# A change to a kernel

A Trainium2 kernel in raw Bass for eight cores. Each change is traced through the code before it is run; then its result is given, and at the end why.

## The inputs

From the reference program:

~~~python
kernel_name = 'mk_conv_preact_d2_conv_nchw32_56c3dd'
_drawn_inputs = setup_inputs
def setup_inputs(seed: int = 0):
    np.random.seed(seed)
    _w = jnp.asarray
    def _rec_inputs():
        import jax
        import jax.numpy as jnp
        _gk = jax.random.key(seed)
        x = 1.508e-05 + 1 * jax.random.normal(jax.random.fold_in(_gk, 1), (8, 32, 512, 512), jnp.float32)
        return x
    x = _rec_inputs()
    def _L0_conv_setup():
        import jax, jax.numpy as jnp
        import numpy as np
        LEVELS = 3
        def _wavelet_pyramid(x, levels=LEVELS):
            B, C, H, W = x.shape
            k1 = jnp.array([0.25, 0.5, 0.25], dtype=x.dtype)
            K = jnp.outer(k1, k1)[None, None]
            result = x
            for level in range(levels):
                sh, sw = (H // 2 ** level, W // 2 ** level)
                if min(sh, sw) <= 2:
                    break
                temp = result[:, :, :sh, :sw].reshape(B * C, 1, sh, sw)
                approx = jax.lax.conv_general_dilated(temp, K, window_strides=(1, 1), padding='SAME', dimension_numbers=('NCHW', 'OIHW', 'NCHW'))
                down = approx[:, :, ::2, ::2][:, :, :sh // 2, :sw // 2]
                result = result.at[:, :, :sh // 2, :sw // 2].set(down.reshape(B, C, sh // 2, sw // 2))
            return result
        key = jax.random.key(seed)
        x = jax.random.normal(key, (8, 32, 512, 512), dtype=jnp.float32)
        return {'x': x}
    _L0_conv_all = _L0_conv_setup()
    _L0_conv_in = {k: v for k, v in _L0_conv_all.items() if k in ()}
    del _L0_conv_all
    def _L1_conv_setup():
        import jax, jax.numpy as jnp
        import numpy as np
        B, C_IN, H, W = (16, 32, 256, 256)
        C_OUT, KH, KW = (32, 3, 3)
        STRIDE = (1, 1)
        PADDING = (1, 1)
        key = jax.random.key(seed)
        kx, kw = jax.random.split(key)
        x = jax.random.normal(kx, (B, C_IN, H, W), dtype=jnp.float32)
        fan_in = C_IN * KH * KW
        bound = float(np.sqrt(6.0 / fan_in))
        weight = jax.random.uniform(kw, (C_OUT, C_IN, KH, KW), dtype=jnp.float32, minval=-bound, maxval=bound)
        bias = jnp.zeros((C_OUT,), dtype=jnp.float32)
        return {'x': x, 'weight': weight, 'bias': bias}
    _L1_conv_all = _L1_conv_setup()
    _L1_conv_in = {k: v for k, v in _L1_conv_all.items() if k in ('weight', 'bias', )}
    del _L1_conv_all
    return {
        "x": x,
        "L1_conv_weight": _L1_conv_in["weight"],
        "L1_conv_bias": _L1_conv_in["bias"],
    }
def setup_inputs(seed=0):
    import zlib
    import numpy as np
    out = dict(_drawn_inputs(seed))
    spreads = {'L1_conv_bias': (0.0, 0.1)}
    factors = {}
    for name, (base, spread) in spreads.items():
        noise = np.random.default_rng([zlib.crc32(name.encode()), seed]).standard_normal(out[name].shape)
        drawn = base * np.exp(spread * noise) if base else spread * noise
        out[name] = jnp.asarray(drawn.astype(out[name].dtype))
    for name, factor in factors.items():
        out[name] = (out[name] * factor).astype(out[name].dtype)
    return out
~~~

## The kernel

This version passes the check below. Parts that the changes do not touch are left out, as marked.

~~~python
from contextlib import ExitStack
import numpy as np
import concourse.bass as bass
from concourse import mybir
from concourse.bass_utils import run_bass_kernel_spmd
ALU = mybir.AluOpType
ACT = mybir.ActivationFunctionType
AX = mybir.AxisListType
F32 = mybir.dt.float32
F16 = mybir.dt.float16
BF16 = mybir.dt.bfloat16
I32 = mybir.dt.int32
P = 128
Q = 4
NB = 4
PAD = 2
EPS = 1e-5
WARMING = 16
E0 = (0.75, 0.625, 0.5625)
LEVELS = 3
RSQRT_SEED = 0x5F3759DF
NEWTON_STEPS = 3
SLOTS = 6
H_SLOTS = (4, 3, 2)
S_DATA = 64.0
T_WEIGHT = 64.0
NQ = 0.25
RING = 16
ROW_ORDER = (0, 2, 1, 3)
def channel_row(p):
    return p % (P // 2) // 2, p // (P // 2) * 2 + p % 2
def reading_order(p):
    return p // Q, p % Q
def row_parts(r):
    return slice(P // 2 * (r // 2) + r % 2, P // 2 * (r // 2) + P // 2, 2)
def matrices(C):
    p = np.arange(P)
    half = P // 2
    c, r = channel_row(p)
    to = r[None, :]
    def same_channel(ci):
        return ci[:, None] == c[None, :]
    def same_group(ci):
        return ci[:, None] // 2 == c[None, :] // 2
    def blur(ci, ri):
        row = ri[:, None]
        middle = ((row == 0) & (to == 0)) | ((row == 2) & (to == 1))
        side = ((row == 1) & (to <= 1)) | ((row == 3) & (to == 1))
        carry = (row == 3) & (to == 0)
        return [(same_channel(ci) * (middle / 8 + side / 16))[:, :half], (same_channel(ci) * carry / 16)[:, :half]]
    def pick(ci):
        return p[:, None] == ci[None, :] // 2 * 2
    ca, ra = reading_order(p)
    order = same_channel(ca) & (ra[:, None] == to)
    eye = p[:, None] == p[None, :]
    centre = same_channel(c) & ((r[:, None] + to // 2 * 2) % Q - to % 2 == 1)
    first = (r == 0)[:, None]
    return np.concatenate([pick(ca), pick(c), *blur(ca, ra), order, *blur(c, r), same_group(ca), same_group(c), eye,
                           centre, first], 1).astype(np.float32)
FIRST_COLUMNS = 5 * P
def weight_rows(weight):
    C = weight.shape[1]
    rows = np.zeros((2, C, 2, 3, 2, C, 2), weight.dtype)
    for half in range(2):
        for e in range(2):
            for window in range(2):
                for s in range(2):
                    ky = (2 * half + e + 2 * window) % Q - s
                    if 0 <= ky < 3:
                        rows[half, :, e, :, window, :, s] = np.transpose(weight[:, :, ky, :], (1, 2, 0))
    return rows.reshape(P, 3, P)
def pyramid_conv(nc, x, w_rows, bias_rows, mats, out):
    C, H, W = x.shape
    assert C * Q == P and H == W
    BLOCKS = H // Q
    G = BLOCKS // NB
    GT = G // 2
    WQ = W // 2
    WX = PAD + W
    WH = W + 2 * PAD
    LW = [W >> (l + 1) for l in range(LEVELS)]
    TOP = BLOCKS // 2
    HALF = P // 2
    GN = float(2 * H * W)
    STEPS1, STEPS2 = G // 2, G // 4
    PART_BLOCKS = TOP // 8
    PART_ORDER = (4, 5, 6, 2, 7, 0, 3, 1)
    PARTS = len(PART_ORDER)
    WRAP = SLOTS
    ORDER = [*range(G - WRAP, G), *range(G - WRAP)]
    FIRST_BLOCK = NB * ORDER[0]
    def slot(n):
        return (G - WRAP + n) % SLOTS
    with ExitStack() as ctx:
        def sb(name, shape, dt=F32):
            return ctx.enter_context(nc.sbuf_tensor(name, shape, dt))
        def sem(name):
            return ctx.enter_context(nc.semaphore(name))
        xs = sb("xs", [P, SLOTS, NB, WX])
        x_top = sb("x_top", [P, TOP, PAD + WQ])
        pyr = sb("pyr", [P, TOP, PAD + WQ])
        work = sb("work", [P, 3 * NB * W])
        hs = sb("hs", [P, H_SLOTS[1] * NB * LW[1] + H_SLOTS[2] * NB * LW[2]])
        matrix = sb("matrix", [P, mats.shape[1]])
        w_raw = sb("w_raw", [P, 3, P])
        w_high = sb("w_high", [P, 3, P], F16)
        w_low = sb("w_low", [P, 3, P], F16)
        sum_stats = sb("sum_stats", [P, 3 * G])
        square_stats = sb("square_stats", [P, G + GT])
        joined_sums = sb("joined_sums", [P, 2, PARTS])
        small = sb("small", [P, 64])
        first_x = sb("first_x", [C, 2])
        bound_row = sb("bound_row", [2, 4])
        pads = sb("pads", [P, 2], F16)
        sums = ctx.enter_context(nc.psum_tensor("sums", [P, 8, W], F32))
        pick_read_w, pick_w, blur_read_w, order_w, blur_later_w, same_read_w, same_w, eye, centre = (
            matrix[:, P * i:P * i + P] for i in range(9))
        first_row = matrix[:, 9 * P:9 * P + 1]
        h1_size = H_SLOTS[1] * NB * LW[1]
        h_rings = [work[:, 0:2 * NB * W].rearrange("p (b w) -> p b w", w=LW[0]),
                   hs[:, 0:h1_size].rearrange("p (b w) -> p b w", w=LW[1]),
                   hs[:, h1_size:].rearrange("p (b w) -> p b w", w=LW[2])]
        unused_squares = work[:, 2 * NB * W:].bitcast(BF16).rearrange("p (s b w) -> p s b w", s=2, w=W)
        late = work[:, 2 * NB * W:]
        w_sum, w_all, ones2 = late[:, 0:P], late[:, P:4 * P].rearrange("p (k m) -> p k m", m=P), late[0:2, 4 * P:5 * P]
        def h_rows(l, i):
            at = NB * (i % H_SLOTS[l])
            return h_rings[l][:, at:at + NB, :]
        def blur_sums(l, i):
            bank = (i % 2, 4 + i % 2, 6)[l]
            return sums[:, bank, 0:2 * LW[l]].rearrange("p (b w) -> p b w", w=LW[l])
        def level_out(l, i):
            return pyr[:, 2 * i:2 * i + 2, PAD:PAD + LW[l]]
        ordered = sums[:, 2:4, :]
        shifts_read, shifts = sums[:, 7, 0:2], sums[:, 7, 2:4]
        totals = sums[:, 7, 8:12]
        totals2 = sums[:, 7, 16:18]
        bias_sums = sums[:, 7, 32:34]
        spread = sums[:, 7, 64:66]
        bound_rows = sums[0:2, 7, P:2 * P]
        ring_size = RING * WH // 2
        x_top_flat = x_top[:].rearrange("p b w -> p (b w)")
        high_a, low_a, high_b, low_b = (
            x_top_flat[:, ring_size * i:ring_size * (i + 1)].bitcast(F16).rearrange("p (b w) -> p b w", w=WH)
            for i in (2, 3, 1, 0))
        rings_a, rings_b = (high_a, low_a), (high_b, low_b)
        ends = hs[:, 0:4 * WH // 2].bitcast(F16).rearrange("p (k w) -> p k w", w=WH)
        above_b, seam_b = (ends[:, 0, :], ends[:, 1, :]), (ends[:, 2, :], ends[:, 3, :])
        COLS = slice(PAD, PAD + W)
        def out_tile(j):
            i = j % 3
            return work[:, i * NB * W:(i + 1) * NB * W].rearrange("p (b w) -> p b w", w=W)
        first_in = sem("first_in")
        taps_in = sem("taps_in")
        matrices_in = sem("matrices_in")
        weights_in = sem("weights_in")
        biases_in = sem("biases_in")
        xs_zeroed = sem("xs_zeroed")
        top_zeroed = sem("top_zeroed")
        xs_in = [sem(f"xs_in{s}") for s in range(SLOTS)]
        raw_in = [sem(f"raw_in{s}") for s in range(SLOTS)]
        top_ordered = sem("top_ordered")
        top_kept = sem("top_kept")
        shift_picked = sem("shift_picked")
        shift_ready = sem("shift_ready")
        dve = sem("dve")
        pool = sem("pool")
        squared = sem("squared")
        h_ready = [sem(f"h_ready{l}") for l in range(LEVELS)]
        summed = [sem(f"summed{l}") for l in range(LEVELS)]
        level_ready = [sem(f"level_ready{l}") for l in range(LEVELS)]
        part1_ready = sem("part1_ready")
        total1_ready = sem("total1_ready")
        mean1_ready = sem("mean1_ready")
        norm1_ready = sem("norm1_ready")
        scalars_ready = sem("scalars_ready")
        kappa_ready = sem("kappa_ready")
        edged = sem("edged")
        w_summed = sem("w_summed")
        ones_ready = sem("ones_ready")
        bound_ready = sem("bound_ready")
        bound_rowed = sem("bound_rowed")
        bound_max = sem("bound_max")
        bound_spread = sem("bound_spread")
        centre_ready = sem("centre_ready")
        part_joined = sem("part_joined")
        part_squared = sem("part_squared")
        scale_j_ready = sem("scale_j_ready")
# ... lines 189 to 205 left out
        def col(n, width=1):
            return small[:, n:n + width]
        shift, minus_shift, part1 = col(0), col(1), col(2, 4)
        mean, delta, delta2, var, varc, r1 = (col(6 + n) for n in range(6))
        one_r1, minus_c0, minus_rm = (col(12 + n) for n in range(3))
        scale_x, scale_j, shift_z = (col(15 + n) for n in range(3))
        kappa, bound = col(18), col(18, 2)
        gain, out_scale, w_gain_c = (col(20 + n) for n in range(3))
        quarter, about_shift, about_mean, lost, outside = (col(23 + n) for n in range(5))
        rest, part2, total2 = col(28, 2), col(30, 2), col(32, 2)
        minus_mean2, varc2, r2, pad_z, out_bias, w_gain = (col(34 + n) for n in range(6))
        mean_r2, bound2 = col(40, 2), col(42, 2)
        seed, half, root, power, bound1, biases = (col(44 + n) for n in range(6))
        edge, row_edge, corner = col(50, LEVELS), col(53, LEVELS), col(56)
        LAST_LEFT, BLURRED_LEFT, BLURRED, LAST_COLUMN = 0, GT, 2 * GT, 2 * GT + G
        SQUARED_LEFT, SQUARED = 0, GT
        def read_group(queue, g):
            for b in range(NB):
                row = Q * (NB * g + b)
                queue.dma_start(xs[:, g % SLOTS, b, PAD:], x[:, row:row + Q, :]).then_inc(xs_in[g % SLOTS], 16)
        def load_group(queue, g, at, left, landed):
            for b in range(NB):
                for half in range(2):
                    row = Q * (NB * g + b) + 2 * half
                    queue.dma_start(xs[HALF * half:HALF * half + HALF, at, b, PAD + left:], x[:, row:row + 2, left:]
                                    ).then_inc(landed, 16)
        def xs_need(g):
            return xs_in[g % SLOTS], 16 * NB * (g // SLOTS + 1)
        def raw_need(n):
            return raw_in[slot(n)], 16 * 2 * NB * (n // SLOTS + 1)
        def ring_tile(rings, s):
            return [ring[:, s % RING, :] for ring in rings]
        def tile(s):
            second = seam_b if s == BLOCKS - 1 else ring_tile(rings_b, s + 1)
            return ring_tile(rings_a, s), second, (FIRST_BLOCK + s) % BLOCKS
        above_tile = (None, above_b, -1)
        batches = []
        for n in range(G):
            if n == 0:
                batches.append((n, [tile(s) for s in range(NB - 1)]))
            elif n == WRAP:
                batches.append((n, [tile(NB * n - 1), above_tile]))
                batches.append((n, [tile(s) for s in range(NB * n, NB * n + NB - 1)]))
            elif n == G - 1:
                batches.append((n, [tile(s) for s in (NB * n - 1, NB * n)]))
                batches.append((n, [tile(s) for s in (NB * n + 1, NB * n + 2)]))
                batches.append((n, [tile(BLOCKS - 1)]))
            else:
                batches.append((n, [tile(s) for s in range(NB * n - 1, NB * n + NB - 1)]))
        LAST_OF = {n: j for j, (n, _) in enumerate(batches)}
        FIRST_SPLITS = 2
        def splits_to(n):
            return FIRST_SPLITS + n
        def conv_to(n):
            return LAST_OF[n] + 1
        def stores(j):
            blocks = [b for _, _, b in batches[j][1]]
            out_rows = out.rearrange("c (b t) w -> c b t w", t=Q)
            found = []
            if blocks == [BLOCKS - 1, -1]:
                for o in range(Q - 1):
                    found.append((o, out_rows[:, BLOCKS - 1:BLOCKS, o + 1, :], slice(0, 1)))
                found.append((Q - 1, out_rows[:, 0:1, 0, :], slice(1, 2)))
                return found
            for o in ROW_ORDER:
                b = blocks[0] + (o == Q - 1)
                found.append((o, out_rows[:, b:b + len(blocks), (o + 1) % Q, :], slice(0, len(blocks))))
            return found
        stored_before = [16 * sum(len(stores(i)) for i in range(j) if i % 3 == j % 3) for j in range(len(batches) + 3)]
        block = ctx.enter_context(nc.Block())
        @block.sync
        def _(sp):
            def load_constants():
                sp.dma_start(w_raw[:], w_rows).then_inc(weights_in, 16)
                sp.dma_start(biases, bias_rows).then_inc(biases_in, 16)
                sp.dma_start(matrix[:, FIRST_COLUMNS:], mats[:, FIRST_COLUMNS:]).then_inc(matrices_in, 16)
            sp.dma_start(matrix[:, 0:FIRST_COLUMNS], mats[:, 0:FIRST_COLUMNS]).then_inc(taps_in, 16)
            for g in range(G):
                if g == G - 8:
                    load_constants()
                if g >= SLOTS:
                    sp.wait_ge(h_ready[0], g - SLOTS + 1)
                    sp.wait_ge(squared, g - SLOTS + 1)
                    sp.wait_ge(top_ordered, min(g - SLOTS + 1, GT))
                read_group(sp, g)
            for n in range(G):
                if n < SLOTS:
                    sp.wait_ge(h_ready[0], G - SLOTS + n + 1)
                    sp.wait_ge(squared, G - SLOTS + n + 1)
                else:
                    sp.wait_ge(low_ready, n - SLOTS + FIRST_SPLITS)
                load_group(sp, ORDER[n], slot(n), WQ if ORDER[n] < GT else 0, raw_in[slot(n)])
            for s in range(3):
                sp.wait_ge(out_stored[s], max(stored_before[j] for j in range(s, len(batches) + 3, 3)))
        @block.vector
        def _(v):
            steps = [0]
            def link(ins, between=None):
                steps[0] += 1
                ins.then_inc(dve, 1)
                at = steps[0]
                if between is not None:
                    between()
                v.wait_ge(dve, at)
            def mark(ins):
                steps[0] += 1
                ins.then_inc(dve, 1)
                return steps[0]
            def side_columns(src, width, dst):
                return nc.vector.tensor_tensor(dst, src[:, :, PAD - 1:PAD - 1 + 2 * width:2],
                                               src[:, :, PAD + 1:PAD + 2 * width:2], ALU.add)
            def middle_columns(src, width, dst, accum_out=None):
                return nc.vector.scalar_tensor_tensor(out=dst, in0=src[:, :, PAD:PAD + 2 * width:2], scalar=2.0, in1=dst,
                                                      op0=ALU.mult, op1=ALU.add, accum_out=accum_out)
            def level_args(l, i):
                return pyr[:, NB * i:NB * i + NB, :], LW[l], h_rows(l, i)
            def level_sides(l, i):
                v.wait_ge(level_ready[l - 1], 2 * (i + 1))
                if i >= H_SLOTS[l]:
                    v.wait_ge(summed[l], i - H_SLOTS[l] + 2)
                return side_columns(*level_args(l, i))
            def level_middles(l, i):
                return middle_columns(*level_args(l, i)).then_inc(h_ready[l], 1)
            for s in range(SLOTS):
                nc.vector.memset(xs[:, s, :, 0:PAD], 0.0)
            nc.vector.memset(pyr[:, :, 0:PAD], 0.0).then_inc(top_zeroed, 1)
            v.wait_ge(top_zeroed, 1)
# ... lines 333 to 335 left out
            for g in range(G):
                whole = xs[:, g % SLOTS]
                dst = h_rows(0, g)
                v.wait_ge(*xs_need(g))
                if g >= H_SLOTS[0]:
                    v.wait_ge(summed[0], g - H_SLOTS[0] + 2)
                at = mark(side_columns(whole, LW[0], dst))
                if g < GT:
                    nc.vector.tensor_reduce(sum_stats[:, LAST_LEFT + g:LAST_LEFT + g + 1], whole[:, :, PAD + WQ - 1],
                                            AX.X, ALU.add)
                nc.vector.tensor_reduce(sum_stats[:, LAST_COLUMN + g:LAST_COLUMN + g + 1], whole[:, :, PAD + W - 1],
# ... lines 347 to 355 left out
                blurred = sum_stats[:, BLURRED + g:BLURRED + g + 1]
                if g < GT:
                    middle_columns(whole, LW[1], dst[:, :, 0:LW[1]], sum_stats[:, BLURRED_LEFT + g:BLURRED_LEFT + g + 1])
                    middle_columns(whole[:, :, WQ:], LW[1], dst[:, :, LW[1]:], blurred).then_inc(h_ready[0], 1)
                else:
                    middle_columns(whole, LW[0], dst, blurred).then_inc(h_ready[0], 1)
                if g == G - 6:
                    v.wait_ge(weights_in, 16)
                    nc.vector.tensor_reduce(bound[:, 1:2], w_raw[:].rearrange("p k m -> p (k m)"), AX.X, ALU.max,
                                            apply_absolute_value=True)
                v.wait_ge(dve, between_at)
                if q is not None:
# ... lines 368 to 391 left out
            link(nc.vector.tensor_scalar(varc, var, 0.0, EPS, ALU.max, ALU.add))
            nc.vector.tensor_scalar(half, varc, -0.5, None, ALU.mult)
            link(nc.vector.tensor_scalar(seed.bitcast(I32), varc.bitcast(I32), 1, None, ALU.arith_shift_right))
            nc.vector.scalar_tensor_tensor(out=outside, in0=totals[:, 3:4], scalar=1 / GN, in1=lost,
                                           op0=ALU.mult, op1=ALU.subtract)
            link(nc.vector.tensor_scalar(r1.bitcast(I32), seed.bitcast(I32), -1.0, float(RSQRT_SEED), ALU.mult, ALU.add))
            for step in range(NEWTON_STEPS):
                link(nc.vector.tensor_scalar(root, r1, r1, half, ALU.mult, ALU.mult))
                link(nc.vector.scalar_tensor_tensor(out=r1, in0=root, scalar=1.5, in1=r1, op0=ALU.add, op1=ALU.mult))
            nc.vector.scalar_tensor_tensor(out=minus_rm, in0=mean, scalar=-1.0, in1=r1, op0=ALU.mult, op1=ALU.mult)
            nc.vector.tensor_scalar(one_r1, r1, 1.0, None, ALU.add).then_inc(norm1_ready, 1)
            v.wait_ge(norm1_ready, 1)
            nc.vector.scalar_tensor_tensor(out=minus_c0, in0=mean, scalar=-1.0, in1=one_r1, op0=ALU.mult, op1=ALU.mult
                                           ).then_inc(centre_ready, 1)
            def join(i):
                first = PART_BLOCKS * PART_ORDER[i]
                rows = pyr[:, first:first + PART_BLOCKS, PAD:]
                v.wait_ge(edged, 1 if first >= TOP // 2 else 2 if first >= TOP // 4 else 3)
                nc.vector.scalar_tensor_tensor(out=rows, in0=rows, scalar=r1, in1=x_top[:, first:first + PART_BLOCKS, PAD:],
                                               op0=ALU.mult, op1=ALU.add, accum_out=joined_sums[:, 0, i:i + 1]
                                               ).then_inc(part_joined, 1)
            link(level_sides(1, STEPS1 - 1))
            level_middles(1, STEPS1 - 1)
            link(level_sides(2, STEPS2 - 2))
            level_middles(2, STEPS2 - 2)
            v.wait_ge(top_kept, GT)
            join(0)
            join(1)
            link(level_sides(2, STEPS2 - 1))
            level_middles(2, STEPS2 - 1)
            v.wait_ge(bound_rowed, 1)
            v.wait_ge(matrices_in, 16)
            link(nc.vector.tensor_reduce(bound_row[:, 0:1], bound_rows, AX.X, ALU.max), lambda: join(2))
            nc.vector.tensor_scalar(bound_row[:, 2:4], eye[0:2, 0:2], bound_row[:, 0:1], None, ALU.mult
                                    ).then_inc(bound_max, 1)
            join(3)
            v.wait_ge(bound_spread, 1)
            nc.vector.tensor_copy(bound2, spread)
            v.wait_ge(kappa_ready, 1)
            link(nc.vector.reciprocal(scale_j, kappa), lambda: join(4))
            nc.vector.tensor_scalar(scale_j, scale_j, S_DATA, None, ALU.mult).then_inc(scale_j_ready, 1)
            link(nc.vector.scalar_tensor_tensor(out=bound1, in0=bound2[:, 1:2], scalar=1.0, in1=bound2[:, 0:1],
                                                op0=ALU.add, op1=ALU.mult), lambda: join(5))
            link(nc.vector.tensor_scalar(power.bitcast(I32), bound1.bitcast(I32), 23, 23,
                                         ALU.arith_shift_right, ALU.logical_shift_left), lambda: join(6))
            nc.vector.tensor_scalar(out_scale, power, 1 / (T_WEIGHT * S_DATA), None, ALU.mult).then_inc(out_scale_ready, 1)
            link(nc.vector.reciprocal(gain, power), lambda: join(7))
            link(nc.vector.tensor_scalar(w_gain_c, kappa, gain, T_WEIGHT, ALU.mult, ALU.mult))
            nc.vector.tensor_scalar(centre, centre, w_gain_c, None, ALU.mult)
            def group_parts(n):
                rows = xs[:, slot(n), :, :]
                if ORDER[n] >= GT:
                    return [(slice(0, W), rows[:, :, PAD:])]
                at = NB * ORDER[n]
                return [(slice(0, WQ), pyr[:, at:at + NB, PAD:]), (slice(WQ, W), rows[:, :, PAD + WQ:])]
            def low_part(n, first=0, last=NB):
                at = NB * n % RING
                for cols, rows in group_parts(n):
                    to = slice(PAD + cols.start, PAD + cols.stop)
                    ins = nc.vector.tensor_tensor(low_a[:, at + first:at + last, to], rows[:, first:last, :],
                                                  high_a[:, at + first:at + last, to], ALU.subtract)
                return ins.then_inc(low_ready, 1)
            def second_windows(n, part, first=0, last=NB):
# ... lines 455 to 457 left out
                if first == 0 and n in (0, WRAP):
                    to = seam_b[part] if n == 0 else above_b[part]
                    nc.vector.tensor_copy(to[0:HALF, COLS], a[0:HALF, s % RING, COLS])
                    lower = [(s + 1, s + last)]
                if first == 0 and n == WRAP:
# ... lines 463 to 473 left out
                for start, stop in runs:
                    at, to = start % RING, (start + 1) % RING
                    ins = nc.vector.tensor_copy(b[HALF:, to:to + stop - start, COLS], a[HALF:, at:at + stop - start, COLS])
                return ins
            fills = iter([])
            def fill():
                step = next(fills, None)
                if step is not None:
                    step()
# ... lines 483 to 495 left out
            def first_low(i):
                return lambda: low_part(0, 2 * i, 2 * i + 2)
            def first_high(i):
                return lambda: second_windows(0, 0, 2 * i, 2 * i + 2)
            def first_second(i):
                def windows():
                    v.wait_ge(low_ready, i + 1)
                    second_windows(0, 1, 2 * i, 2 * i + 2).then_inc(split_ready, 1)
                return windows
# ... lines 505 to 515 left out
            link(nc.vector.tensor_tensor(w_gain, r2, w_gain_c, ALU.mult))
            middle = dict(in0=w_raw[:, 1, :], scalar=w_gain, in1=centre, op0=ALU.mult, op1=ALU.add)
            nc.vector.scalar_tensor_tensor(out=w_high[:, 1, :], **middle).then_inc(weights_ready, 1)
            nc.vector.scalar_tensor_tensor(out=w_all[:, 1, :], **middle).then_inc(weights_whole, 1)
# ... lines 520 to 540 left out
        def _(g):
            steps = [0]
            def link(ins):
                steps[0] += 1
                ins.then_inc(pool, 1)
                g.wait_ge(pool, steps[0])
# ... lines 547 to 554 left out
            g.wait_ge(matrices_in, 16)
            link(nc.gpsimd.tensor_scalar(row_edge, edge, first_row, None, ALU.mult))
            link(nc.gpsimd.tensor_scalar(corner, row_edge[:, 2:3], E0[2], None, ALU.mult))
            def add_edge(to, scalar):
                return nc.gpsimd.tensor_scalar(to, to, scalar, None, ALU.add)
            level_blocks = [slice(TOP // 2, TOP), slice(TOP // 4, TOP // 2), slice(0, TOP // 4)]
            done = [(h_ready[1], STEPS1), (h_ready[2], STEPS2), (level_ready[2], STEPS2)]
# ... lines 562 to 587 left out
            for i in range(2):
                for to in (above_b[i], seam_b[i]):
                    of = pads[:, i:i + 1].broadcast_to([P, 2])
                    ins = nc.gpsimd.tensor_copy(to[:, PAD - 1:PAD + W + 1:W + 1], of)
                link(ins)
                ins = nc.gpsimd.tensor_copy(above_b[i][HALF:, COLS], pads[HALF:, i:i + 1].broadcast_to([HALF, W]))
                if i == 0:
                    link(ins)
            ins.then_inc(pads_ready, 1)
        @block.scalar
        def _(act):
            def take(l, i):
                act.wait_ge(summed[l], i + 1)
                nc.scalar.copy(level_out(l, i), blur_sums(l, i)).then_inc(level_ready[l], 1)
            act.dma_start(first_x[:], x[:, 0, 0:2]).then_inc(first_in, 16)
            act.wait_ge(shift_ready, 1)
            for g in range(G):
                act.wait_ge(*xs_need(g))
                if g >= 2:
                    act.wait_ge(squared, g - 1)
                parts = [(slice(0, W), xs[:, g % SLOTS, :, PAD:], SQUARED + g)]
                if g < GT:
                    parts = [(slice(0, WQ), xs[:, g % SLOTS, :, PAD:PAD + WQ], SQUARED_LEFT + g),
                             (slice(WQ, W), xs[:, g % SLOTS, :, PAD + WQ:], SQUARED + g)]
                for cols, src, at in parts:
                    ins = nc.scalar.activation(unused_squares[:, g % 2, :, cols], src, ACT.Square,
                                               bias=minus_shift, accum_out=square_stats[:, at:at + 1])
                ins.then_inc(squared, 1)
                if g < GT:
                    act.wait_ge(top_ordered, g + 1)
                    nc.scalar.copy(x_top[:, NB * g:NB * g + NB, PAD:],
                                   ordered.rearrange("p k (b w) -> p (k b) w", w=WQ)).then_inc(top_kept, 1)
                if g >= 1:
                    take(0, g - 1)
                if g >= 5 and g % 2 == 1:
                    take(1, (g - 5) // 2)
                if g >= 10 and g % 4 == 2:
                    take(2, (g - 10) // 4)
            take(0, G - 1)
            take(1, STEPS1 - 2)
            def group_rows(n):
                rows = xs[:, slot(n), :, :]
                if ORDER[n] >= GT:
                    return [(slice(PAD, PAD + W), rows[:, :, PAD:], scale_x)]
                at = NB * ORDER[n]
                return [(slice(PAD, PAD + WQ), pyr[:, at:at + NB, PAD:], scale_j),
                        (slice(PAD + WQ, PAD + W), rows[:, :, PAD + WQ:], scale_x)]
            def group_z(n):
                act.wait_ge(*raw_need(n))
                for _, rows, scale in group_rows(n):
                    ins = nc.scalar.activation(rows, rows, ACT.Identity, bias=shift_z, scale=scale)
                ins.then_inc(z_ready, 1)
            def group_high(n):
                act.wait_ge(z_ready, n + 1)
                at = NB * n % RING
                for cols, rows, _ in group_rows(n):
                    ins = nc.scalar.copy(high_a[:, at:at + NB, cols], rows)
                ins.then_inc(high_ready, 1)
            act.wait_ge(centre_ready, 1)
            take(1, STEPS1 - 1)
            for i in range(PARTS):
                if i == 1:
                    take(2, STEPS2 - 2)
                elif i == 2:
                    take(2, STEPS2 - 1)
                    act.wait_ge(scalars_ready, 1)
                    group_z(0)
                first = PART_BLOCKS * PART_ORDER[i]
                act.wait_ge(part_joined, i + 1)
                nc.scalar.activation(x_top[:, first:first + PART_BLOCKS, PAD:], pyr[:, first:first + PART_BLOCKS, PAD:],
                                     ACT.Square, bias=minus_c0, accum_out=joined_sums[:, 1, i:i + 1]
                                     ).then_inc(part_squared, 1)
            act.wait_ge(part_squared, PARTS)
            act.wait_ge(scale_j_ready, 1)
            group_high(0)
            group_z(1)
# ... lines 664 to 666 left out
            group_high(2)
            act.wait_ge(out_scale_ready, 1)
            act.wait_ge(bias_ready, 1)
            for j, (n, tiles) in enumerate(batches):
                act.wait_ge(conv_ready, j + 1)
                if j >= 3:
                    act.wait_ge(out_stored[j % 3], stored_before[j])
                bank = NB * (j % 2)
                count = len(tiles)
                nc.scalar.activation(out_tile(j)[:, 0:count], sums[:, bank:bank + count, :], ACT.Identity,
                                     bias=out_bias, scale=out_scale).then_inc(out_ready, 1)
                if j == LAST_OF[n] and n + 4 < G:
                    group_z(n + 4)
                act.wait_ge(out_ready, j + 1)
                for o, rows, of in stores(j):
                    act.dma_start(rows, out_tile(j)[row_parts(o), of]).then_inc(out_stored[j % 3], 16)
                if j == LAST_OF[n] and n + 3 < G:
                    group_high(n + 3)
        @block.tensor
        def _(pe):
            def blur(l, i):
                ring, to = h_rings[l], blur_sums(l, i)
                both_w = blur_read_w if l == 0 else blur_later_w
                blur_w, carry_w = both_w[:, 0:HALF], both_w[:, HALF:]
                at = NB * (i % H_SLOTS[l])
                even, odd = ring[:, at:at + NB:2, :], ring[:, at + 1:at + NB:2, :]
                nc.tensor.matmul(to[0:HALF], blur_w, even, start=True, stop=False)
                nc.tensor.matmul(to[HALF:], blur_w, odd, start=True, stop=False)
                if at:
                    nc.tensor.matmul(to[0:HALF], carry_w, ring[:, at - 1:at + 2:2, :], start=False, stop=True)
                else:
                    nc.tensor.matmul(to[0:HALF, 1:2], carry_w, ring[:, 1:2, :], start=False, stop=i == 0)
                    if i:
                        last = NB * H_SLOTS[l] - 1
                        nc.tensor.matmul(to[0:HALF, 0:1], carry_w, ring[:, last:last + 1, :], start=False, stop=True)
                return nc.tensor.matmul(to[HALF:], carry_w, even, start=False, stop=True)
            def blur_step(l, i):
                pe.wait_ge(h_ready[l], i + 1)
                banks = (2, 2, 1)[l]
                if i >= banks:
                    pe.wait_ge(level_ready[l], i - banks + 1)
                blur(l, i).then_inc(summed[l], 1)
            pe.wait_ge(taps_in, 16)
            pe.wait_ge(first_in, 16)
            nc.tensor.matmul(shifts_read, pick_read_w[0:C, :], first_x[:], start=True, stop=True)
            nc.tensor.matmul(shifts, pick_w[0:C, :], first_x[:], start=True, stop=True).then_inc(shift_picked, 1)
            for g in range(G):
                if g == G - 1:
                    pe.wait_ge(matrices_in, 16)
                    pe.wait_ge(part1_ready, 1)
                    nc.tensor.matmul(totals, same_read_w, part1, start=True, stop=True).then_inc(total1_ready, 1)
                if g < GT:
                    pe.wait_ge(*xs_need(g))
                    if g >= 1:
                        pe.wait_ge(top_kept, g)
                    for k in range(2):
                        ins = nc.tensor.matmul(ordered[:, k, :], order_w, xs[:, g % SLOTS, 2 * k:2 * k + 2, PAD:PAD + WQ],
                                               start=True, stop=True)
                    ins.then_inc(top_ordered, 1)
                blur_step(0, g)
                if g >= 4 and g % 2 == 0:
                    blur_step(1, g // 2 - 2)
                if g >= 9 and g % 4 == 1:
                    blur_step(2, (g - 9) // 4)
            blur_step(1, STEPS1 - 2)
            blur_step(1, STEPS1 - 1)
            blur_step(2, STEPS2 - 2)
            pe.wait_ge(kappa_ready, 1)
            nc.tensor.matmul(bound_rows, bound, eye, start=True, stop=True).then_inc(bound_rowed, 1)
            blur_step(2, STEPS2 - 1)
            pe.wait_ge(ones_ready, 1)
            pe.wait_ge(bound_max, 1)
            nc.tensor.matmul(spread, ones2, bound_row[:, 2:4], start=True, stop=True).then_inc(bound_spread, 1)
            pe.wait_ge(part2_ready, 1)
            nc.tensor.matmul(totals2, same_w, part2, start=True, stop=True).then_inc(total2_ready, 1)
            TAPS = [(kx, weights, part) for kx in (1, 0, 2)
                    for weights, part in ((w_high, 0), (w_low, 0), (w_high, 1))]
            def conv(j, taps, tiles):
                for kx, weights, part in taps:
                    for i in tiles:
                        for window in range(2):
                            rows = batches[j][1][i][window]
                            if rows is None:
                                continue
                            half_m = slice(HALF * window, HALF * window + HALF)
                            mm = nc.tensor.matmul(sums[half_m, NB * (j % 2) + i, :], weights[:, kx, half_m],
                                                  rows[part][:, kx + PAD - 1:kx + PAD - 1 + W],
                                                  start=(kx, weights, part) == TAPS[0],
                                                  stop=(kx, weights, part) == TAPS[-1])
                return mm
            pe.wait_ge(high_ready, 1)
            any_rows = high_a[:, 0, COLS]
            for _ in range(WARMING):
                nc.tensor.matmul(sums[:, 3, :], any_rows[:, 0:P], any_rows, start=True, stop=True)
            pe.wait_ge(w_summed, 1)
            pe.wait_ge(mean_ready, 1)
            nc.tensor.matmul(bias_sums, w_sum, mean_r2, start=True, stop=True).then_inc(bias_summed, 1)
            for j, (n, tiles) in enumerate(batches):
                every = range(len(tiles))
                if j == 0:
                    pe.wait_ge(split_ready, 1)
                    pe.wait_ge(weights_ready, 1)
                    conv(0, [tap for tap in TAPS[:3] if tap[1] is w_high], [0])
                    pe.wait_ge(weights_ready, 2)
                    conv(0, [tap for tap in TAPS[:3] if tap[1] is w_low], [0])
                    pe.wait_ge(weights_ready, 3)
                    pe.wait_ge(pads_ready, 1)
                    conv(0, [tap for tap in TAPS[3:-1] if tap[1] is w_high], [0])
                    pe.wait_ge(weights_ready, 4)
                    conv(0, [tap for tap in TAPS[3:] if tap[1] is w_low] + TAPS[-1:], [0])
                    pe.wait_ge(split_ready, 2)
                    conv(0, TAPS, every[1:]).then_inc(conv_ready, 1)
                    continue
                if j == 1:
                    pe.wait_ge(bias_ready, 1)
                else:
                    pe.wait_ge(out_ready, j - 1)
                pe.wait_ge(split_ready, splits_to(n))
                if n >= WRAP:
                    pe.wait_ge(pads_ready, 2)
                conv(j, TAPS, every).then_inc(conv_ready, 1)
    return nc
def kernel(x, L1_conv_weight, L1_conv_bias):
    x = np.ascontiguousarray(x)
    cores, C, H, W = x.shape
    shared = {
        "w_rows": weight_rows(np.asarray(L1_conv_weight)),
        "bias_rows": np.ascontiguousarray(np.asarray(L1_conv_bias)[channel_row(np.arange(P))[0]][:, None]),
        "mats": matrices(C),
    }
    in_maps = [{"x": x[core], **shared} for core in range(cores)]
    nc = bass.Bass("TRN2", target_bir_lowering=False, dynamic_dma_scratch_size=1024)
    args = {n: nc.dram_tensor(n, a.shape, mybir.dt.from_np(a.dtype), kind="ExternalInput").ap()
            for n, a in in_maps[0].items()}
    out = nc.dram_tensor("out", (C, H, W), F32, kind="ExternalOutput").ap()
    pyramid_conv(nc, args["x"], args["w_rows"], args["bias_rows"], args["mats"], out)
    r = run_bass_kernel_spmd(nc, in_maps, core_ids=list(range(cores)))
    return np.stack([m["out"] for m in r.results])
~~~

## The check

Each version is built for the chip and then run in the instruction-level simulator with its race detector on. The run must end, and the outputs must be finite and agree with the reference within bounds. A version can fail by a data race, a semaphore race, a deadlock, NaN or inf, wrong values, a read of memory that it has not written, or a refusal by the build. The simulator fills memory that was never written with NaN and refuses most reads of bytes that still belong to an earlier tile.

## Change 1, to the kernel above

~~~diff
--- before.py
+++ after.py
@@ -51,13 +51,12 @@
     def pick(ci):
         return p[:, None] == ci[None, :] // 2 * 2
     ca, ra = reading_order(p)
-    order = same_channel(ca) & (ra[:, None] == to)
     eye = p[:, None] == p[None, :]
     centre = same_channel(c) & ((r[:, None] + to // 2 * 2) % Q - to % 2 == 1)
     first = (r == 0)[:, None]
-    return np.concatenate([pick(ca), pick(c), *blur(ca, ra), order, *blur(c, r), same_group(ca), same_group(c), eye,
+    return np.concatenate([pick(ca), pick(c), *blur(ca, ra), *blur(c, r), same_group(ca), same_group(c), eye,
                            centre, first], 1).astype(np.float32)
-FIRST_COLUMNS = 5 * P
+FIRST_COLUMNS = 4 * P
 def weight_rows(weight):
     C = weight.shape[1]
     rows = np.zeros((2, C, 2, 3, 2, C, 2), weight.dtype)
@@ -113,9 +112,9 @@
         bound_row = sb("bound_row", [2, 4])
         pads = sb("pads", [P, 2], F16)
         sums = ctx.enter_context(nc.psum_tensor("sums", [P, 8, W], F32))
-        pick_read_w, pick_w, blur_read_w, order_w, blur_later_w, same_read_w, same_w, eye, centre = (
-            matrix[:, P * i:P * i + P] for i in range(9))
-        first_row = matrix[:, 9 * P:9 * P + 1]
+        pick_read_w, pick_w, blur_read_w, blur_later_w, same_read_w, same_w, eye, centre = (
+            matrix[:, P * i:P * i + P] for i in range(8))
+        first_row = matrix[:, 8 * P:8 * P + 1]
         h1_size = H_SLOTS[1] * NB * LW[1]
         h_rings = [work[:, 0:2 * NB * W].rearrange("p (b w) -> p b w", w=LW[0]),
                    hs[:, 0:h1_size].rearrange("p (b w) -> p b w", w=LW[1]),
@@ -127,11 +126,10 @@
             at = NB * (i % H_SLOTS[l])
             return h_rings[l][:, at:at + NB, :]
         def blur_sums(l, i):
-            bank = (i % 2, 4 + i % 2, 6)[l]
+            bank = (i % 4, 4 + i % 2, 6)[l]
             return sums[:, bank, 0:2 * LW[l]].rearrange("p (b w) -> p b w", w=LW[l])
         def level_out(l, i):
             return pyr[:, 2 * i:2 * i + 2, PAD:PAD + LW[l]]
-        ordered = sums[:, 2:4, :]
         shifts_read, shifts = sums[:, 7, 0:2], sums[:, 7, 2:4]
         totals = sums[:, 7, 8:12]
         totals2 = sums[:, 7, 16:18]
@@ -159,7 +157,6 @@
         top_zeroed = sem("top_zeroed")
         xs_in = [sem(f"xs_in{s}") for s in range(SLOTS)]
         raw_in = [sem(f"raw_in{s}") for s in range(SLOTS)]
-        top_ordered = sem("top_ordered")
         top_kept = sem("top_kept")
         shift_picked = sem("shift_picked")
         shift_ready = sem("shift_ready")
@@ -279,6 +276,12 @@
                 sp.dma_start(w_raw[:], w_rows).then_inc(weights_in, 16)
                 sp.dma_start(biases, bias_rows).then_inc(biases_in, 16)
                 sp.dma_start(matrix[:, FIRST_COLUMNS:], mats[:, FIRST_COLUMNS:]).then_inc(matrices_in, 16)
+            def keep_top(g):
+                sp.wait_ge(*xs_need(g))
+                for r in range(Q):
+                    sp.dma_start(x_top[row_parts(r), NB * g:NB * g + NB, PAD:], xs[r:P:Q, g % SLOTS, :, PAD:PAD + WQ]
+                                 ).then_inc(top_kept, 16)
+            LAG = 3
             sp.dma_start(matrix[:, 0:FIRST_COLUMNS], mats[:, 0:FIRST_COLUMNS]).then_inc(taps_in, 16)
             for g in range(G):
                 if g == G - 8:
@@ -286,8 +289,10 @@
                 if g >= SLOTS:
                     sp.wait_ge(h_ready[0], g - SLOTS + 1)
                     sp.wait_ge(squared, g - SLOTS + 1)
-                    sp.wait_ge(top_ordered, min(g - SLOTS + 1, GT))
+                    sp.wait_ge(top_kept, 16 * Q * min(g - SLOTS + 1, GT))
                 read_group(sp, g)
+                if LAG <= g < GT + LAG:
+                    keep_top(g - LAG)
             for n in range(G):
                 if n < SLOTS:
                     sp.wait_ge(h_ready[0], G - SLOTS + n + 1)
@@ -414,7 +419,7 @@
             level_middles(1, STEPS1 - 1)
             link(level_sides(2, STEPS2 - 2))
             level_middles(2, STEPS2 - 2)
-            v.wait_ge(top_kept, GT)
+            v.wait_ge(top_kept, 16 * Q * GT)
             join(0)
             join(1)
             link(level_sides(2, STEPS2 - 1))
@@ -613,10 +618,6 @@
                     ins = nc.scalar.activation(unused_squares[:, g % 2, :, cols], src, ACT.Square,
                                                bias=minus_shift, accum_out=square_stats[:, at:at + 1])
                 ins.then_inc(squared, 1)
-                if g < GT:
-                    act.wait_ge(top_ordered, g + 1)
-                    nc.scalar.copy(x_top[:, NB * g:NB * g + NB, PAD:],
-                                   ordered.rearrange("p k (b w) -> p (k b) w", w=WQ)).then_inc(top_kept, 1)
                 if g >= 1:
                     take(0, g - 1)
                 if g >= 5 and g % 2 == 1:
@@ -702,7 +703,7 @@
                 return nc.tensor.matmul(to[HALF:], carry_w, even, start=False, stop=True)
             def blur_step(l, i):
                 pe.wait_ge(h_ready[l], i + 1)
-                banks = (2, 2, 1)[l]
+                banks = (4, 2, 1)[l]
                 if i >= banks:
                     pe.wait_ge(level_ready[l], i - banks + 1)
                 blur(l, i).then_inc(summed[l], 1)
@@ -715,14 +716,6 @@
                     pe.wait_ge(matrices_in, 16)
                     pe.wait_ge(part1_ready, 1)
                     nc.tensor.matmul(totals, same_read_w, part1, start=True, stop=True).then_inc(total1_ready, 1)
-                if g < GT:
-                    pe.wait_ge(*xs_need(g))
-                    if g >= 1:
-                        pe.wait_ge(top_kept, g)
-                    for k in range(2):
-                        ins = nc.tensor.matmul(ordered[:, k, :], order_w, xs[:, g % SLOTS, 2 * k:2 * k + 2, PAD:PAD + WQ],
-                                               start=True, stop=True)
-                    ins.then_inc(top_ordered, 1)
                 blur_step(0, g)
                 if g >= 4 and g % 2 == 0:
                     blur_step(1, g // 2 - 2)
~~~

### Trace

1. Hunks in order.
   - `matrices`: the `order` block goes, and `FIRST_COLUMNS` falls from 5P to 4P.
   - Matrix views: eight instead of nine; `first_row` moves to column 8P.
   - `blur_sums`: level 0 uses banks `i % 4` instead of `i % 2`; the `ordered` view of banks 2 and 3 goes.
   - Semaphore `top_ordered` goes.
   - SP: new `keep_top(g)`, four SBUF-to-SBUF DMAs from `xs` to `x_top`, each adding 16 to `top_kept`; `LAG = 3`.
   - SP reuse wait: `top_ordered` becomes `top_kept` at `16 * Q * min(g - SLOTS + 1, GT)`; `keep_top(g - LAG)` follows the read.
   - Vector: the wait on `top_kept` becomes `16 * Q * GT`.
   - Scalar: the PSUM copy into `x_top`, with its wait, goes.
   - PE: `banks` for level 0 becomes 4; the two ordering matmuls and their waits go.

2. Matrix columns. `blur(...)` returns two blocks of 64 columns, so each call is P wide. The new order is pick_read, pick, blur_read, blur_later, same_read, same, eye, centre, first: eight blocks of 128 and one column. The eight unpacked names follow this order and `first_row` sits at 8P. The first load of 512 columns covers all four matrices that PE reads behind `taps_in`. The later ones come behind `matrices_in`. Closed by the order of the concatenate.

3. Level-0 banks. Level 0 takes 0 to 3, level 1 takes 4 and 5, level 2 takes 6, and bank 7 holds the small sums. For i=4, bank 0 again, PE waits for `level_ready[0]` >= 1, which is `take(0, 0)`. For i=31, bank 3, it waits for 28, so step 27 has been copied out. The count with `banks` 4 is `i - 3`, which is right. The accumulation starts are per bank and on separate partition halves, so no other open group is cleared. Does anything else use banks 2 and 3 early? The `WARMING` matmuls on bank 3 follow `high_ready`, which the scalar queue signals after `take(0, G - 1)`. No conflict follows here.

4. Geometry of `keep_top`. The source is `xs[r:P:Q, g % SLOTS, :, PAD:PAD + WQ]`: 32 partitions, 4 blocks, 256 columns. The destination is `x_top[row_parts(r), NB * g:NB * g + NB, PAD:]`. For r=0 it is partitions 0, 2, ..., 62; for r=3 it is 65, 67, ..., 127. Each has 32 partitions, 4 blocks and 256 columns. Source partition 4c+r goes to channel c, row r under `channel_row`: p%64//2 is c and p//64*2+p%2 is r. The values match the former permutation. Only dim 0 steps over partitions, both memories are SBUF, and source and destination are F32, so an SP-issued copy needs no cast. Legal and correctly placed.

5. Source readiness. `keep_top(g)` waits on `xs_need(g)`. At trip g=3 it is group 0: `xs_in[0]` >= 64, four DMAs of 16. At trip 9 it is group 6: `xs_in[0]` >= 128. The next writes to that slot come at trip 12, later on the SP queue. So the increments counted cannot come from a later group. No deadlock either: `read_group` for that group was issued three trips earlier and its landing needs nothing further.

6. Slot reuse. Before `read_group(sp, g)`, SP waits for `h_ready[0]`, `squared` and `top_kept`. At g=6 the wait is `top_kept` >= 64. Which keep DMAs have been issued then? Trip 3 issued `keep_top(0)`, trip 4 issued `keep_top(1)`, trip 5 issued `keep_top(2)`. That is 12 DMAs and up to 192 increments on the one semaphore, and the wait needs 64. Is completion of group 0 implied by 64? Only if the DMAs finish in issue order.

7. Testing that order. SP does not wait for `top_kept` between `keep_top(0)`, `keep_top(1)` and `keep_top(2)`; each waits only on its own `xs_in` slot. The Trainium skill's DMA page states that completion is not FIFO per issuing engine, and that two DMAs in flight sharing one semaphore can let a wait pass early because the later DMA's increments fill the count. HWDGE makes this sharper: an engine count k below 16 posts 16 − k at once. For 32 partitions on the outer dim of both sides k is 16, so increments come per engine, yet engines finish independently. So 64 may be made of increments of groups 1 and 2 while some transfer of group 0 still reads slot 0.

8. Could another wait of that trip close it? `h_ready[0]` >= 1 and `squared` >= 1 concern DVE and ACT reading group 0; neither follows the keep DMAs. `xs_in[1]` and `xs_in[2]`, waited inside the later `keep_top` calls, speak of loads only. No other wait of that trip orders group 0's copy before `read_group(sp, 6)`, which writes slot 0.

9. Middle and late trips. At g=12 the wait is 448 (groups 0 to 6), while groups 0 to 8 have been issued, 576 possible. At g=18 the wait is 832 with 15 groups issued, 960 possible. At g=19 it is 896 with all 16 issued, 1024. At g=21 it is 1024 against 1024, exact. So the ambiguity is present from trip 6 to trip 20 and only the last waits are sound. The earlier scheme counted in-order PE increments, and the loads here use one semaphore per slot, which avoids it.

10. Vector's wait of 16 * 4 * 16 = 1024 is the full total, so `join` reads `x_top` after every copy has landed. The scalar squares write `x_top` only after `part_joined`, which follows that wait. The scalar queue's lost copy therefore loses no needed order. The `high_a` and `low_a` aliases in `x_top` are written after `part_squared` reaches 8.

11. Removed waits. PE's `xs_need` went with its only direct reads of `xs`; `blur` reads rings behind `h_ready`. The scalar wait on `top_ordered` guarded only the removed copy. The `take` order is unchanged. Parts of the vector body are left out, so uses there are not judged. A stall is not seen: every `top_kept` count waited for is at or below what SP has already issued.

12. Weighing. Placement, banks, matrix columns and totals hold. The one fault is the partial-count wait on `top_kept` with three groups in flight. It is in the program on every schedule, first at g=6. Its consequence is a possible overwrite of `xs` slot 0 during the copy, a data race, but the cause and the thing a checker meets at the wait itself is the count that different DMAs' increments can meet. Forecast: a semaphore race on `top_kept`, with a data race on `xs` as the second possibility.

Verdict before the run: it fails with a semaphore race (chance of passing: 6 in 100).

### Result

The version failed with a semaphore race.

~~~text
SemaphoreRace: SP (I-88) waits for semaphore $119 top_kept >= 64, which can be met by SP (I-64) (incremented it to 16), SP (I-65) (incremented it to 32), SP (I-66) (incremented it to 48), SP (I-67) (incremented it to 64) and also by SP (I-82) (incremented it to 144), SP (I-83) (incremented it to 160), SP (I-84) (incremented it to 176), SP (I-85) (incremented it to 192): on hardware the wait may pass after either.
~~~

## Trying a fix

Steps 6 and 7 found this fault. The wait of I-88 for 64 precedes `read_group(sp, 6)`. I-64 to I-67 are group 0's copies, I-82 to I-85 group 2's; group 1's lie between. One semaphore per slot separates them.

~~~diff
--- before.py
+++ after.py
@@ -158,5 +158,5 @@
         xs_in = [sem(f"xs_in{s}") for s in range(SLOTS)]
         raw_in = [sem(f"raw_in{s}") for s in range(SLOTS)]
-        top_kept = sem("top_kept")
+        top_kept = [sem(f"top_kept{s}") for s in range(SLOTS)]
         shift_picked = sem("shift_picked")
         shift_ready = sem("shift_ready")
@@ -229,4 +229,6 @@
         def xs_need(g):
             return xs_in[g % SLOTS], 16 * NB * (g // SLOTS + 1)
+        def kept_need(g):
+            return top_kept[g % SLOTS], 16 * Q * (g // SLOTS + 1)
         def raw_need(n):
             return raw_in[slot(n)], 16 * 2 * NB * (n // SLOTS + 1)
@@ -281,5 +283,5 @@
                 for r in range(Q):
                     sp.dma_start(x_top[row_parts(r), NB * g:NB * g + NB, PAD:], xs[r:P:Q, g % SLOTS, :, PAD:PAD + WQ]
-                                 ).then_inc(top_kept, 16)
+                                 ).then_inc(top_kept[g % SLOTS], 16)
             LAG = 3
             sp.dma_start(matrix[:, 0:FIRST_COLUMNS], mats[:, 0:FIRST_COLUMNS]).then_inc(taps_in, 16)
@@ -290,5 +292,6 @@
                     sp.wait_ge(h_ready[0], g - SLOTS + 1)
                     sp.wait_ge(squared, g - SLOTS + 1)
-                    sp.wait_ge(top_kept, 16 * Q * min(g - SLOTS + 1, GT))
+                    if g - SLOTS < GT:
+                        sp.wait_ge(*kept_need(g - SLOTS))
                 read_group(sp, g)
                 if LAG <= g < GT + LAG:
@@ -420,5 +423,6 @@
             link(level_sides(2, STEPS2 - 2))
             level_middles(2, STEPS2 - 2)
-            v.wait_ge(top_kept, 16 * Q * GT)
+            for kept in range(GT - SLOTS, GT):
+                v.wait_ge(*kept_need(kept))
             join(0)
             join(1)
~~~

Trip g waits for group g - 6, issued at trip g - 3; the next copy on that semaphore is issued at trip g + 3, after the wait. Vector waits for groups 10 to 15, the last of each slot: totals 192 four times and 128 twice, together 1024. No count exceeds its issues. The risks are five extra semaphores, left-out uses of `top_kept`, and a second fault in the copies or banks that the first one hid. Chance of passing: 88 in 100.

The patched version passed the check.

The run confirms per-slot waits and Vector's six final waits under this check; it was not run on a chip. The patch cures the fault and keeps the copies, banks and matrix columns. `LAG` still leaves up to three groups' copies in flight before each slot wait, and once `g - SLOTS` reaches `GT` no wait on `top_kept` precedes a read, since those groups are not copied; the waits on `h_ready[0]` and `squared` stand. The hunks were tested only together, and none is proven alone.

## Why change 1 failed

The deciding rule is on the Trainium skill's DMA page: completion is not FIFO per issuing engine, so later DMAs sharing a semaphore can fill an earlier count. The kernel before the change waited on `top_ordered`, raised by matmuls that complete in program order. A run on a chip could go wrong in the same way: the page reports stale data on trn2 from shared DMA semaphores; this kernel was not run there.

The trace in hindsight. The forecast was right. Step 7 decided it. Recounted, step 9 holds: 448 against 576 at g = 12, 832 against 960 at 18, 896 against 1024 at 19, and equality first at 21. Step 10's ordering of `low_a` rests partly on left-out vector lines. The result settles which fault is met first, the semaphore rather than step 12's possible data race on `xs`; the patched version orders that overwrite too. Steps 2 to 4 hold for that version under this check.

To carry over. When a copy moves from an in-order engine to DMAs, check every wait for part of a semaphore's total: if the increments of later DMAs on that semaphore are ordered neither after the wait nor after the increments it counts, the count does not identify the earlier DMAs. One semaphore per in-flight slot gives that order, where each slot's next DMA is issued only after the wait for its last one.
